# A change to a kernel

A Trainium2 kernel in Tile for eight cores. Each change is traced through the code before it is run; then its result is given, and at the end why.

## The inputs

The reference program's inputs, by name, type and shape, before any split over the cores:

~~~text
x: bfloat16 [4, 512, 512]
ctx_1024: bfloat16 [4, 512, 256]
g_xattn: bfloat16 [1]
g_ffn: bfloat16 [1]
L0_xattn_Wq: bfloat16 [128, 256]
L0_xattn_bq: bfloat16 [128]
L0_xattn_Wk: bfloat16 [128, 256]
L0_xattn_bk: bfloat16 [128]
L0_ffn_Wg_s: bfloat16 [512, 352]
L0_ffn_Wu_s: bfloat16 [512, 352]
L0_ffn_Wd_s: bfloat16 [352, 512]
L0_ffn_Wg: bfloat16 [8, 512, 352]
L0_ffn_Wu: bfloat16 [8, 512, 352]
L0_ffn_Wd: bfloat16 [8, 352, 512]
L0_ffn_Wr: bfloat16 [512, 8]
L0_ffn_br: bfloat16 [8]
L0_ffn_rb: bfloat16 [8]
~~~

## The kernel

This version passes the check below.

~~~python
from concourse import bass, mybir
from concourse.libnrt import PhysicalAddress, get_dma_mask_from_physical, logical_to_physical_core_id
F32 = mybir.dt.float32
BF16 = mybir.dt.bfloat16
F16 = mybir.dt.float16
U32 = mybir.dt.uint32
I32 = mybir.dt.int32
AF = mybir.ActivationFunctionType
ALU = mybir.AluOpType
AX = mybir.AxisListType
EN = mybir.EngineType
E = 8
H = 352
D = 512
HB = (0, 128, 224)
C = 256
PAD = 768
def input_shard_spec():
    return {
        "x": (("core_a", "core_b"), "hbm", None),
        "ctx_1024": (("core_a", "core_b"), None, None),
    }
def rank_in_chip(arm):
    return arm.logical % 8
def root_of(arm):
    phys = logical_to_physical_core_id(arm.logical - arm.logical % 8, arm.node_id_4, trn_type="TRN2")
    return PhysicalAddress.from_phys(phys, node_id=arm.node_id_4), get_dma_mask_from_physical(arm.pa.phys, phys)
def kernel(tc, ins, outs):
    nc = tc.nc
    out = outs[0]
    with (
        tc.sbuf_pool(name="const", bufs=1) as cp,
        tc.sbuf_pool(name="w", bufs=1) as wp,
        tc.sbuf_pool(name="big", bufs=1) as bp,
        tc.sbuf_pool(name="work", bufs=3) as kp,
        tc.psum_pool(name="ps", bufs=1) as pp,
    ):
        ctxs = [bp.tile([128, 2, 256], BF16, name=f"ctxs{i}") for i in range(2)]
        ctx_v = ins["ctx_1024"][0].rearrange("(t p) c -> p t c", p=128)
        nc.sync.dma_start(out=ctxs[0][:], in_=ctx_v[:, 0:2, :])
        nc.scalar.dma_start(out=ctxs[1][:], in_=ctx_v[:, 2:4, :])
        nc.scalar.preload_act_table_set("natural_log_exp_and_others")
        xs = bp.tile([128, 2, 512], BF16, name="xs")
        nc.sync.dma_start(out=xs[:], in_=ins["x"][0].rearrange("(t p) n -> p t n", p=128))
        wqk = [cp.tile([128, 256], BF16, name=f"wqk{i}") for i in range(2)]
        nc.scalar.dma_start(out=wqk[1][:], in_=ins["L0_xattn_Wk"][:, :])
        nc.sync.dma_start(out=wqk[0][:], in_=ins["L0_xattn_Wq"][:, :])
        ident = cp.tile([128, 128], BF16, name="ident")
        nc.gpsimd.memset(ident[:], 0.0)
        nc.gpsimd.affine_select(out=ident[:], in_=ident[:], compare_op=ALU.not_equal, fill=1.0, base=0, pattern=[[-1, 128]], channel_multiplier=1)
        bqk = cp.tile([128, 2], BF16, name="bqk")
        gg = cp.tile([128, 2], BF16, name="gg")
        nc.sync.dma_start(out=bqk[:, 1:2], in_=ins["L0_xattn_bk"][:].rearrange("(p o) -> p o", o=1))
        nc.sync.dma_start(out=bqk[:, 0:1], in_=ins["L0_xattn_bq"][:].rearrange("(p o) -> p o", o=1))
        nc.sync.dma_start(out=gg[:, 0:1], in_=ins["g_xattn"][:].unsqueeze(0).broadcast_to([128, 1]))
        nc.gpsimd.dma_start(out=gg[:, 1:2], in_=ins["g_ffn"][:].unsqueeze(0).broadcast_to([128, 1]))
        wr = cp.tile([128, 4, E], BF16, name="wr")
        nc.gpsimd.dma_start(out=wr[:], in_=ins["L0_ffn_Wr"][:, :].rearrange("(k p) e -> p k e", p=128))
        rbias = cp.tile([1, 2, E], BF16, name="rbias")
        nc.gpsimd.dma_start(out=rbias[:, 0, :], in_=ins["L0_ffn_br"][:].unsqueeze(0))
        nc.gpsimd.dma_start(out=rbias[:, 1, :], in_=ins["L0_ffn_rb"][:].unsqueeze(0))
        junk = cp.tile([128, 512], BF16, name="junk")
        nc.vector.memset(junk[:], 0.0)
        epsc = cp.tile([128, 1], F32, name="epsc")
        nc.vector.memset(epsc[:], 1e-5)
        ones = cp.tile([128, 128], BF16, name="ones")
        nc.vector.memset(ones[:], 1.0)
        iota8 = cp.tile([128, 4, E], F32, name="iota8")
        nc.gpsimd.iota(iota8[:], pattern=[[0, 4], [1, E]], base=0, channel_multiplier=0, allow_small_or_imprecise_dtypes=True)
        iotap = cp.tile([128, 512], F16, name="iotap")
        nc.gpsimd.iota(iotap[:], pattern=[[1, 512]], base=1, channel_multiplier=0, allow_small_or_imprecise_dtypes=True)
        info = cp.tile([1, 24], I32, name="info")
        for i, v in enumerate((1, C, 3, 2)):
            nc.gpsimd.memset(info[0:1, 16 + i:17 + i], v)
        pb = cp.tile([128, 2, 16], F32, name="pb")
        nc.gpsimd.memset(pb[:], 0.0)
        iota1 = cp.tile([128, C], BF16, name="iota1")
        nc.gpsimd.iota(iota1[:], pattern=[[1, C]], base=1, channel_multiplier=0, allow_small_or_imprecise_dtypes=True)
        upper = cp.tile([128, 128], BF16, name="upper")
        nc.gpsimd.affine_select(out=upper[:], in_=ones[:], compare_op=ALU.is_ge, fill=0.0, base=0, pattern=[[1, 128]], channel_multiplier=-1)
        wgs, wus, wds = [], [], []
        for e in range(E + 1):
            if e == 0:
                g_, u_, d_ = (ins[f"L0_ffn_W{c}_s"][:, :] for c in "gud")
            else:
                g_, u_, d_ = (ins[f"L0_ffn_W{c}"][e - 1] for c in "gud")
            wg = wp.tile([128, 4, H], BF16, name=f"wg{e}")
            wu = wp.tile([128, 4, H], BF16, name=f"wu{e}")
            wd = wp.tile([128, 3, D], BF16, name=f"wd{e}")
            nc.sync.dma_start(out=wg[:], in_=g_.rearrange("(k p) h -> p k h", p=128))
            nc.sync.dma_start(out=wu[:], in_=u_.rearrange("(k p) h -> p k h", p=128))
            nc.gpsimd.memset(wd[0:32, 2, :], 0.0)
            nc.sync.dma_start(out=wd[:, 0:2, :], in_=d_[0:256].rearrange("(k p) h -> p k h", p=128))
            nc.sync.dma_start(out=wd[32:128, 2, :], in_=d_[256:352])
            wgs.append(wg)
            wus.append(wu)
            wds.append(wd)
        tg = cp.tile([128, 2], F32, name="tg")
        eg = cp.tile([128, 2], F32, name="eg")
        bqkf = cp.tile([128, 2], F32, name="bqkf")
        x1 = [bp.tile([128, 512], F32, name=f"x1{l}") for l in range(2)]
        xb = [bp.tile([128, 512], BF16, name=f"xb{l}") for l in range(2)]
        xbT = bp.tile([128, 2, 4, 128], BF16, name="xbT")
        with tc.manual_schedule(engines={EN.PE, EN.DVE, EN.Activation}):
            wj = pp.tile([128, 512], F32, name="wj", tag="s1")
            def spin(n, cols=128, w=wj):
                for _ in range(n):
                    nc.tensor.matmul(w[:, 0:cols], lhsT=junk[:, 0:128], rhs=junk[:, 0:cols], start=True, stop=True)
            ctp = [pp.tile([128, 512], BF16, name=f"ctp{c}", tag="UG"[c]) for c in range(2)]
            ctxT = [bp.tile([128, 512], BF16, name=f"ctxT{c}") for c in range(2)]
            st1 = cp.tile([128, 2, 6], F32, name="st1")
            mv1 = cp.tile([128, 2, 2], F32, name="mv1")
            rs1 = cp.tile([128, 2], F32, name="rs1")
            nb1 = cp.tile([128, 1], F32, name="nb1")
            def ctx_flip(t, c):
                nc.tensor.transpose(ctp[c][:, t * 128:(t + 1) * 128], ctxs[t // 2][:, t % 2, c * 128:(c + 1) * 128], ident[:])
            spin(4, 512)
            spin(2)
            ctx_flip(0, 0)
            ctx_flip(1, 0)
            ctx_flip(0, 1)
            ctx_flip(1, 1)
            ctx_flip(2, 0)
            ctx_flip(3, 0)
            nc.vector.tensor_copy(out=ctxT[0][:], in_=ctp[0][:])
            ctx_flip(2, 1)
            ctx_flip(3, 1)
            nc.scalar.copy(out=ctxT[1][:], in_=ctp[1][:])
            nc.vector.bn_stats(out=st1[:, 0, :], in_=xs[:, 0, :])
            spin(5)
            wtp = pp.tile([128, 2, 2, 128], BF16, name="wtp", tag="s0")
            wqkT = cp.tile([128, 2, 2, 128], BF16, name="wqkT")
            for w in (1, 0):
                for c in range(2):
                    nc.tensor.transpose(wtp[:, w, c, :], wqk[w][:, c * 128:(c + 1) * 128], ident[:])
            nc.vector.tensor_copy(out=wqkT[:], in_=wtp[:])
            nc.vector.tensor_copy(out=bqkf[:], in_=bqk[:])
            nc.vector.tensor_scalar(out=tg[:, 0:1], in0=gg[:, 0:1], scalar1=40.0, scalar2=None, op0=ALU.min)
            spin(4)
            nc.vector.bn_stats(out=st1[:, 1, :], in_=xs[:, 1, :])
            for l in range(2):
                nc.vector.bn_aggr(out=mv1[:, l, :], in_=st1[:, l, :])
            nc.scalar.activation(out=rs1[:], in_=mv1[:, :, 1], func=AF.Ln, bias=epsc[:])
            nc.scalar.activation(out=rs1[:], in_=rs1[:], func=AF.Exp, scale=-0.5)
            nc.scalar.activation(out=eg[:, 0:1], in_=tg[:, 0:1], func=AF.Exp, scale=2.0)
            q = [bp.tile([128, 512], BF16, name=f"q{w}") for w in range(2)]
            for w in (1, 0):
                qp = pp.tile([128, 512], F32, name=f"qp{w}", tag=f"s{2 + w}")
                for c in range(2):
                    nc.tensor.matmul(qp[:], lhsT=wqkT[:, w, c, :], rhs=ctxT[c][:], start=(c == 0), stop=(c == 1))
                if w == 0:
                    nc.vector.tensor_scalar(out=q[0][:], in0=qp[:], scalar1=bqkf[:, 0:1], scalar2=None, op0=ALU.add)
                else:
                    nc.scalar.activation(out=q[1][:], in_=qp[:], func=AF.Identity, bias=bqkf[:, 1:2])
            xn = [bp.tile([128, 512], BF16, name=f"xn{l}") for l in range(2)]
            xnT = [bp.tile([128, 4, 128], BF16, name=f"xnT{l}") for l in range(2)]
            nc.vector.tensor_scalar(out=nb1[:], in0=mv1[:, 1, 0:1], scalar1=rs1[:, 1:2], scalar2=-1.0, op0=ALU.mult, op1=ALU.mult)
            spin(4)
            nc.scalar.activation(out=xn[1][:], in_=xs[:, 1, :], func=AF.Identity, scale=rs1[:, 1:2], bias=nb1[:])
            nc.vector.tensor_scalar(out=xn[0][:], in0=xs[:, 0, :], scalar1=mv1[:, 0, 0:1], scalar2=rs1[:, 0:1], op0=ALU.subtract, op1=ALU.mult)
            xm = []
            st2 = cp.tile([128, 2, 4, 6], F32, name="st2")
            def gate(i):
                nc.vector.tensor_scalar(out=eg[:, i:i + 1], in0=eg[:, i:i + 1], scalar1=1.0, scalar2=None, op0=ALU.add)
                nc.vector.reciprocal(out=eg[:, i:i + 1], in_=eg[:, i:i + 1])
                nc.vector.tensor_scalar(out=tg[:, i:i + 1], in0=eg[:, i:i + 1], scalar1=-2.0, scalar2=1.0, op0=ALU.mult, op1=ALU.add)
            eps, nmx, pes, zs, dgs, pts = {}, {}, {}, {}, {}, {}
            def energy(t):
                eps[t] = pp.tile([128, 512], F32, name="ep", tag=("s0", "s1", "U", "s0")[t])
                nc.tensor.matmul(eps[t][:], lhsT=q[0][:, t * 128:(t + 1) * 128], rhs=q[1][:], start=True, stop=True)
            def top(t):
                nmx[t] = kp.tile([128, 1], F32, name="nmx")
                nc.vector.reduce_max(out=nmx[t][:], in_=eps[t][:], axis=AX.X, negate=True)
            def expo(t):
                pes[t] = kp.tile([128, 512], BF16, name="pe")
                zs[t] = kp.tile([128, 1], F32, name="z")
                nc.scalar.activation(out=pes[t][:], in_=eps[t][:], func=AF.Exp, bias=nmx[t][:], accum_out=zs[t][:])
            def diag(t):
                rz = kp.tile([128, 1], F32, name="rz")
                nc.vector.reciprocal(out=rz[:], in_=zs[t][:])
                dgs[t] = kp.tile([128, 128], BF16, name="dg")
                nc.vector.tensor_scalar(out=dgs[t][:], in0=ident[:], scalar1=rz[:], scalar2=tg[:, 0:1], op0=ALU.mult, op1=ALU.mult)
            def flip(t):
                ptp = pp.tile([128, 4, 128], F32, name="ptp", tag="GU"[t % 2])
                for j in range(4):
                    nc.tensor.matmul(ptp[:, j, :], lhsT=pes[t][:, j * 128:(j + 1) * 128], rhs=dgs[t][:], start=True, stop=True)
                pts[t] = kp.tile([128, 4, 128], BF16, name="pt")
                nc.scalar.copy(out=pts[t][:], in_=ptp[:])
            def mix(t):
                cs = slice(t * 128, (t + 1) * 128)
                for l in range(2):
                    nc.tensor.matmul(xm[l][:, cs], lhsT=ident[:], rhs=xs[:, l, cs], start=True, stop=False)
                    for j in range(4):
                        nc.tensor.matmul(xm[l][:, cs], lhsT=xnT[l][:, j, :], rhs=pts[t][:, j, :], start=False, stop=(j == 3))
            def stats(t):
                cs = slice(t * 128, (t + 1) * 128)
                for l in range(2):
                    nc.vector.bn_stats(out=st2[:, l, t, :], in_=xm[l][:, cs])
            gate(0)
            spin(4)
            energy(0)
            energy(1)
            energy(2)
            top(0)
            expo(0)
            top(1)
            expo(1)
            top(2)
            xtp = [pp.tile([128, 4, 128], BF16, name=f"xtp{l}", tag=f"s{3 - l}") for l in range(2)]
            for l in range(2):
                for j in range(4):
                    nc.tensor.transpose(xtp[l][:, j, :], xn[l][:, j * 128:(j + 1) * 128], ident[:])
            diag(0)
            expo(2)
            nc.vector.tensor_copy(out=xnT[0][:], in_=xtp[0][:])
            wh = pp.tile([128, 512], F32, name="wh", tag="G")
            spin(2, 512, wh)
            energy(3)
            flip(0)
            wm = pp.tile([128, 512], F32, name="wm", tag="s1")
            spin(1, 512, wm)
            diag(1)
            nc.vector.tensor_copy(out=xnT[1][:], in_=xtp[1][:])
            flip(1)
            top(3)
            xm += [pp.tile([128, 512], F32, name=f"xm{l}", tag=f"s{3 - l}") for l in range(2)]
            mix(0)
            expo(3)
            diag(2)
            stats(0)
            flip(2)
            mix(1)
            diag(3)
            flip(3)
            stats(1)
            mix(2)
            nc.vector.tensor_scalar(out=tg[:, 1:2], in0=gg[:, 1:2], scalar1=40.0, scalar2=None, op0=ALU.min)
            nc.scalar.activation(out=eg[:, 1:2], in_=tg[:, 1:2], func=AF.Exp, scale=2.0)
            stats(2)
            gate(1)
            wk = pp.tile([128, 512], F32, name="wk", tag="s1")
            spin(1, 512, wk)
            mix(3)
            stats(3)
            spin(6, 512, wk)
            nc.scalar.copy(out=x1[0][:], in_=xm[0][:])
            mv2 = cp.tile([128, 2, 2], F32, name="mv2")
            rs2 = cp.tile([128, 2], F32, name="rs2")
            nb2 = cp.tile([128, 1], F32, name="nb2")
            for l in range(2):
                nc.vector.bn_aggr(out=mv2[:, l, :], in_=st2[:, l, :, :].rearrange("p a b -> p (a b)"))
            nc.scalar.activation(out=rs2[:], in_=mv2[:, :, 1], func=AF.Ln, bias=epsc[:])
            nc.scalar.activation(out=rs2[:], in_=rs2[:], func=AF.Exp, scale=-0.5)
            nc.vector.tensor_scalar(out=nb2[:], in0=mv2[:, 1, 0:1], scalar1=rs2[:, 1:2], scalar2=-1.0, op0=ALU.mult, op1=ALU.mult)
            nc.vector.tensor_scalar(out=xb[0][:], in0=xm[0][:], scalar1=mv2[:, 0, 0:1], scalar2=rs2[:, 0:1], op0=ALU.subtract, op1=ALU.mult)
            nc.scalar.activation(out=xb[1][:], in_=xm[1][:], func=AF.Identity, scale=rs2[:, 1:2], bias=nb2[:])
            x2p = [pp.tile([128, 4, 128], BF16, name=f"x2p{l}", tag=("s0", "U")[l]) for l in range(2)]
            for l in (1, 0):
                for j in range(4):
                    nc.tensor.transpose(x2p[l][:, j, :], xb[l][:, j * 128:(j + 1) * 128], ident[:])
            nc.scalar.copy(out=xbT[:, 1], in_=x2p[1][:])
            nc.vector.tensor_copy(out=xbT[:, 0], in_=x2p[0][:])
            nc.scalar.copy(out=x1[1][:], in_=xm[1][:])
        sg = [bp.tile([128, 3, C], BF16, name=f"sg{i}") for i in range(2)]
        uc = [bp.tile([128, 3, C], BF16, name=f"uc{i}") for i in range(2)]
        yP = [bp.tile([128, 2, PAD], BF16, name=f"yP{c}") for c in range(2)]
        for t_ in sg + uc:
            nc.gpsimd.memset(t_[:], 0.0)
        rt = pp.tile([128, 64], F32, name="rt", tag="s1")
        xgp = [pp.tile([128, 2, C], F32, name=f"xgp{i}", tag=("s0", "s3")[i]) for i in range(2)]
        sel = [bp.tile([128, 2, C], BF16, name=f"sel{e}") for e in range(E)]
        selP = [bp.tile([128, 512], BF16, name=f"selP{l}") for l in range(2)]
        selT = bp.tile([128, 4, 2, 128], BF16, name="selT")
        pr = [nc.tensor.shape_register(e) for e in range(E)]
        ar = [nc.scalar.shape_register(e) for e in range(2 * E)]
        ob = [bp.tile([128, 256], BF16, name=f"ob{i}") for i in range(4)]
        def glu_mm(w_, p_, rhs_of, bs=range(3)):
            for b in bs:
                for k in range(4):
                    o_, r_ = rhs_of(p_[:, b, :], k)
                    nc.tensor.matmul(o_, lhsT=w_[:, k, HB[b]:HB[b] + 128], rhs=r_, start=(k == 0), stop=(k == 3))
        with tc.manual_schedule(engines={EN.PE, EN.DVE, EN.Activation}):
            for l in (1, 0):
                lp = rt[:, l * E:(l + 1) * E]
                nc.tensor.matmul(lp, lhsT=ones[0:1, :], rhs=rbias[:, 0, :], start=True, stop=False)
                nc.tensor.matmul(lp, lhsT=ones[0:1, :], rhs=rbias[:, 1, :], start=False, stop=False)
                for k in range(4):
                    nc.tensor.matmul(lp, lhsT=xbT[:, l, k, :], rhs=wr[:, k, :], start=False, stop=(k == 3))
            mx = cp.tile([128, 2, 8], F32, name="mx")
            ix = cp.tile([128, 2, 8], U32, name="ix")
            for l in range(2):
                nc.vector.max(out=mx[:, l, :], in_=rt[:, l * E:(l + 1) * E])
            for l in range(2):
                nc.vector.max_index(out=ix[:, l, :], in_max=mx[:, l, :], in_values=rt[:, l * E:(l + 1) * E])
            s = cp.tile([128, 2, 2], F32, name="s")
            nc.vector.tensor_scalar(out=s[:], in0=mx[:, :, 0:2], scalar1=-85.0, scalar2=None, op0=ALU.max)
            nc.scalar.activation(out=s[:], in_=s[:], func=AF.Exp, scale=-1.0)
            oh = cp.tile([128, 4, E], F32, name="oh")
            nc.vector.tensor_tensor(out=oh[:].rearrange("p (l k) e -> p l k e", l=2), in0=iota8[:].rearrange("p (l k) e -> p l k e", l=2), in1=ix[:, :, 0:2].unsqueeze(3).broadcast_to([128, 2, 2, E]), op=ALU.is_equal)
            oh4 = oh[:].rearrange("p (l k) e -> p l k e", l=2)
            msk = cp.tile([128, 2, E], BF16, name="msk")
            nc.vector.tensor_tensor(out=msk[:], in0=oh4[:, :, 0, :], in1=oh4[:, :, 1, :], op=ALU.add)
            shr = lambda o, k: (o.rearrange("p (l t) -> p l t", l=2), xbT[:, :, k, :])
            gp_ = pp.tile([128, 3, C], F32, name="gp", tag="G")
            up_ = pp.tile([128, 3, C], F32, name="up", tag="U")
            glu_mm(wgs[0], gp_, shr, (0, 1))
            y0 = pp.tile([128, 2, C], F32, name="y0", tag="s2")
            nc.tensor.matmul(y0[:], lhsT=junk[:, 0:128], rhs=junk[:], start=True, stop=True)
            cum = rt[:, 16:32].rearrange("p (l e) -> p l e", l=2)
            cnt = rt[:, 32:40]
            nc.tensor.matmul(cum[:, 0, :], lhsT=upper[:], rhs=msk[:, 0, :], start=True, stop=True)
            nc.tensor.matmul(cum[:, 1, :], lhsT=upper[:], rhs=msk[:, 1, :], start=True, stop=False)
            nc.tensor.matmul(cum[:, 1, :], lhsT=ones[:], rhs=msk[:, 0, :], start=False, stop=True)
            nc.tensor.matmul(cnt, lhsT=ones[:], rhs=msk[:, 0, :], start=True, stop=False)
            nc.tensor.matmul(cnt, lhsT=ones[:], rhs=msk[:, 1, :], start=False, stop=True)
            glu_mm(wgs[0], gp_, shr, (2,))
            ssg = bp.tile([128, 3, C], BF16, name="ssg")
            nc.scalar.activation(out=ssg[:], in_=gp_[:], func=AF.Silu)
            nc.vector.tensor_scalar(out=s[:], in0=s[:], scalar1=1.0, scalar2=None, op0=ALU.add)
            sm = cp.tile([128, 2, 1], F32, name="sm")
            nc.vector.tensor_tensor(out=sm[:], in0=s[:, :, 0:1], in1=s[:, :, 1:2], op=ALU.add)
            nc.vector.reciprocal(out=sm[:], in_=sm[:])
            pm = cp.tile([128, 2, E], F32, name="pm")
            nc.vector.tensor_tensor(out=pm[:], in0=cum, in1=msk[:], op=ALU.mult)
            nc.vector.tensor_scalar(out=info[0:1, 0:E], in0=cnt[0:1, :], scalar1=1.0, scalar2=float(C), op0=ALU.max, op1=ALU.min)
            def pick(e, en=nc.vector):
                for l in range(2):
                    en.tensor_scalar(out=sel[e][:, l, :], in0=iota1[:], scalar1=pm[:, l, e:e + 1], scalar2=None, op0=ALU.is_equal)
            def gather(e):
                for k in range(4):
                    for l in range(2):
                        nc.tensor.matmul(xgp[k // 2][:, k % 2, :].shape_from_register(pr[e]), lhsT=xb[l][:, k * 128:(k + 1) * 128], rhs=sel[e][:, l, :].shape_from_register(pr[e]), start=(l == 0), stop=(l == 1))
                xg = kp.tile([128, 4, C], BF16, name="xg")
                return xg
            def take(e, xg):
                for i in range(2):
                    nc.scalar.activation(out=xg[:, 2 * i:2 * i + 2, :].shape_from_register(ar[2 * e + 1]), in_=xgp[i][:].shape_from_register(ar[2 * e + 1]), func=AF.Copy)
            pick(0)
            glu_mm(wus[0], up_, shr, (0, 1))
            why = "the loads are clamped when they are written"
            _, pn = nc.values_load_multi_w_load_instructions(info[0:1, 0:E], engines=[EN.PE], min_val=1, max_val=C, skip_runtime_bounds_check_because=why)
            for h in range(2):
                nc.tensor.move_shape(pr[4 * h:4 * h + 4], [[(1, pn[4 * h + i])] for i in range(4)])
            _, an = nc.values_load_multi_w_load_instructions(info[0:1, 0:E], engines=[EN.Activation], min_val=1, max_val=C, skip_runtime_bounds_check_because=why)
            _, ak = nc.values_load_multi_w_load_instructions(info[0:1, 16:20], engines=[EN.Activation], min_val=1, max_val=C, skip_runtime_bounds_check_because=why)
            for h in range(4):
                nc.scalar.move_shape(ar[4 * h:4 * h + 4], [[(ak[0], an[2 * h + i // 2]), (ak[1], ak[2 + i % 2]), (ak[0], ak[0]), (ak[0], ak[0])] for i in range(4)])
            xg = gather(0)
            take(0, xg)
            glu_mm(wus[0], up_, shr, (2,))
            pick(1)
            for e in range(5, E):
                pick(e, nc.gpsimd)
            wv = cp.tile([128, 2, 2], F32, name="wv")
            nc.vector.tensor_tensor(out=wv[:, :, 0:1], in0=s[:, :, 1:2], in1=sm[:], op=ALU.mult)
            nc.vector.tensor_tensor(out=wv[:, :, 1:2], in0=s[:, :, 0:1], in1=sm[:], op=ALU.mult)
            nc.vector.tensor_copy(out=pb[:, 0, 9:16], in_=cnt[:, 0:7])
            nc.vector.tensor_tensor(out=pb[:, 1, 8:16], in0=pb[:, 0, 8:16], in1=pb[:, 0, 7:15], op=ALU.add)
            nc.vector.tensor_tensor(out=pb[:, 0, 8:16], in0=pb[:, 1, 8:16], in1=pb[:, 1, 6:14], op=ALU.add)
            nc.vector.tensor_tensor(out=pb[:, 1, 8:16], in0=pb[:, 0, 8:16], in1=pb[:, 0, 4:12], op=ALU.add)
            nc.vector.tensor_copy(out=info[0:1, 8:16], in_=pb[0:1, 1, 8:16])
            gpos = cp.tile([128, 2, E], F32, name="gpos")
            nc.vector.tensor_tensor(out=gpos[:], in0=cum, in1=pb[:, 1, 8:16].unsqueeze(1).broadcast_to([128, 2, E]), op=ALU.add)
            hs = bp.tile([128, 3, C], BF16, name="hs")
            nc.vector.tensor_tensor(out=hs[:], in0=up_[:], in1=ssg[:], op=ALU.mult)
            for l in range(2):
                nc.vector.tensor_tensor(out=oh4[:, l], in0=oh4[:, l], in1=gpos[:, l, :].unsqueeze(1).broadcast_to([128, 2, E]), op=ALU.mult)
            gk = cp.tile([128, 4], F32, name="gk")
            nc.vector.reduce_sum(out=gk[:], in_=oh[:], axis=AX.X)
            pick(2)
            tmp = [bp.tile([128, 512], BF16, name=f"tmp{l}") for l in range(2)]
            def place(l, en, i):
                if i < 2:
                    en.tensor_scalar(out=(tmp, selP)[i][l][:], in0=iotap[:], scalar1=gk[:, 2 * l + i:2 * l + i + 1], scalar2=wv[:, l, i:i + 1], op0=ALU.is_equal, op1=ALU.mult)
                else:
                    en.tensor_tensor(out=selP[l][:], in0=selP[l][:], in1=tmp[l][:], op=ALU.add)
            for i in range(3):
                place(0, nc.gpsimd, i)
            hq = {}
            def down(e, cb, out_):
                for b in range(3):
                    nc.tensor.matmul(out_.shape_from_register(pr[e]), lhsT=wds[e + 1][:, b, cb * 128:cb * 128 + 128], rhs=hq[e][:, b, :].shape_from_register(pr[e]), start=(b == 0), stop=(b == 2))
            def downs(e, c, y_, en):
                for cb in range(2):
                    down(e, 2 * c + cb, y_[:, cb, :])
                if en is nc.vector:
                    nc.vector.tensor_copy(out=yP[c][:, :, bass.ds(do[e], C)], in_=y_[:])
                else:
                    nc.scalar.copy(out=yP[c][:, :, bass.ds(ao[e], C)], in_=y_[:])
            for e in range(E):
                gp_ = pp.tile([128, 3, C], F32, name="gp", tag="G")
                up_ = pp.tile([128, 3, C], F32, name="up", tag="U")
                ro = lambda o, k, e=e, xg=xg: (o.shape_from_register(pr[e]), xg[:, k, :].shape_from_register(pr[e]))
                glu_mm(wgs[e + 1], gp_, ro)
                nc.scalar.activation(out=sg[e % 2][:].shape_from_register(ar[2 * e]), in_=gp_[:].shape_from_register(ar[2 * e]), func=AF.Silu)
                if e + 1 < E:
                    xg = gather(e + 1)
                    take(e + 1, xg)
                if e == 0:
                    _, ao = nc.values_load_multi_w_load_instructions(info[0:1, 8:16], engines=[EN.Activation], min_val=0, max_val=512, skip_runtime_bounds_check_because=why)
                if e == 4:
                    _, do = nc.values_load_multi_w_load_instructions(info[0:1, 8:16], engines=[EN.DVE], min_val=0, max_val=512, skip_runtime_bounds_check_because=why)
                    y1 = pp.tile([128, 2, C], F32, name="y1", tag="s1")
                    nc.tensor.matmul(y1[:], lhsT=junk[:, 0:128], rhs=junk[:], start=True, stop=True)
                if e > 3:
                    downs(e - 4, 1, y1, nc.vector)
                if e == 7:
                    stp = pp.tile([128, 4, 2, 128], BF16, name="stp", tag="s0")
                    for j in range(4):
                        for l in range(2):
                            nc.tensor.transpose(stp[:, j, l, :], selP[l][:, j * 128:(j + 1) * 128], ident[:])
                    nc.vector.tensor_copy(out=selT[:], in_=stp[:])
                    y2 = pp.tile([128, 2, C], F32, name="y2", tag="s3")
                    nc.tensor.matmul(y2[:], lhsT=junk[:, 0:128], rhs=junk[:], start=True, stop=True)
                glu_mm(wus[e + 1], up_, ro)
                nc.scalar.activation(out=uc[e % 2][:].shape_from_register(ar[2 * e]), in_=up_[:].shape_from_register(ar[2 * e]), func=AF.Copy)
                if e > 0:
                    downs(e - 1, 0, y0, nc.scalar)
                hq[e] = bp.tile([128, 3, C], BF16, name=f"hT{e}")
                nc.vector.tensor_tensor(out=hq[e][:], in0=uc[e % 2][:], in1=sg[e % 2][:], op=ALU.mult)
                if e < 2:
                    pick(3 + e)
                elif e < 5:
                    place(1, nc.vector, e - 2)
            ys = {}
            op = {}
            def shared_down(l, c, tag):
                op[l, c] = pp.tile([128, 256], F32, name=f"op{l}{c}", tag=tag)
                for b in range(3):
                    nc.tensor.matmul(op[l, c][:], lhsT=hs[:, b, l * 128:(l + 1) * 128], rhs=wds[0][:, b, c * 256:c * 256 + 256], start=(b == 0), stop=False)
            def spread(c, tags):
                ys[c] = [bp.tile([128, 2, 256], BF16, name=f"ys{c}_{h}") for h in range(2)]
                for h in range(2):
                    tp = pp.tile([128, 2, 256], BF16, name="tp", tag=tags[h])
                    for i in range(2):
                        for cb in range(2):
                            nc.tensor.transpose(tp[:, i, cb * 128:(cb + 1) * 128], yP[c][:, cb, (2 * h + i) * 128:(2 * h + i + 1) * 128], ident[:])
                    if h == 1 - c:
                        nc.scalar.copy(out=ys[c][h][:], in_=tp[:])
                    else:
                        nc.vector.tensor_copy(out=ys[c][h][:], in_=tp[:])
            def combine(l, c):
                for j in range(4):
                    nc.tensor.matmul(op[l, c][:], lhsT=selT[:, j, l, :], rhs=ys[c][j // 2][:, j % 2, :], start=False, stop=(j == 3))
                nc.vector.scalar_tensor_tensor(out=ob[2 * c + l][:], in0=op[l, c][:], scalar=tg[:, 1:2], in1=x1[l][:, c * 256:c * 256 + 256], op0=ALU.mult, op1=ALU.add)
            shared_down(0, 0, "G")
            downs(4, 1, y1, nc.scalar)
            y3 = pp.tile([128, C], F32, name="y3", tag="s0")
            nc.tensor.matmul(y3[:], lhsT=junk[:, 0:128], rhs=junk[:, 0:C], start=True, stop=True)
            down(7, 0, y0[:, 0, :])
            down(7, 1, y3[:])
            nc.vector.tensor_copy(out=yP[0][:, 0, bass.ds(do[7], C)], in_=y0[:, 0, :])
            nc.scalar.copy(out=yP[0][:, 1, bass.ds(ao[7], C)], in_=y3[:])
            shared_down(1, 0, "U")
            downs(5, 1, y2, nc.scalar)
            spread(0, ("s0", "s2"))
            downs(6, 1, y1, nc.scalar)
            downs(7, 1, y2, nc.scalar)
            combine(0, 0)
            combine(1, 0)
            shared_down(0, 1, "s0")
            shared_down(1, 1, "s2")
            spread(1, ("s1", "s3"))
            combine(0, 1)
            combine(1, 1)
        ov = out[:, :, :].rearrange("b (h t p) n -> p (b h) t n", h=2, t=2)
        ev = [bp.tile([128, 7, 256], BF16, name=f"ev{i}") for i in range(4)]
        dst = [lambda r, i=i: ov[:, r, i % 2, i // 2 * 256:i // 2 * 256 + 256] for i in range(4)]
        with tc.collective(replica_groups=[list(range(8))], shared_outs=[t[:] for t in ev], sems=4) as cc:
            for arm in tc.SwitchCoreId([EN.Pool, EN.SP]):
                me = rank_in_chip(arm)
                root, mask = root_of(arm)
                if me == 0:
                    cc.wait_entry_barrier(synchronizes=[t[:] for t in ev])
                    inc = 0
                    for r in range(1, 8):
                        p_ = logical_to_physical_core_id(arm.logical + r, arm.node_id_4, trn_type="TRN2")
                        inc += bin(get_dma_mask_from_physical(p_, arm.pa.phys)).count("1")
                    for i in range(4):
                        for j in ((0, 1), (), (2,), (3,))[i]:
                            nc.sync.dma_start(out=dst[j](0), in_=ob[j][:])
                        cc.wait_inc(cc.sems[i], inc, acquire=[ev[i][:]])
                        nc.sync.dma_start(out=dst[i](slice(1, 8)), in_=ev[i][:])
                else:
                    for i in range(4):
                        cc.remote_dma(ev[i][:, me - 1], ob[i][:], remote_sem=cc.sems[i], pid=root.pnc, routing_id=root.rid, dma_engine_mask=mask)
~~~

## The check

Each version is built for the chip and then run in the instruction-level simulator with its race detector on. The run must end, and the outputs must be finite and agree with the reference within bounds. A version can fail by a data race, a semaphore race, a deadlock, NaN or inf, wrong values, a read of memory that it has not written, or a refusal by the build. The simulator fills memory that was never written with NaN and refuses most reads of bytes that still belong to an earlier tile. Tile gives a tile its slot at its first write; tiles of one tag take their slots in the order in which the code first writes them, while other ready work may be reordered; a deadlock over slots is found when the kernel is built.

## Change 1, to the kernel above

~~~diff
--- before.py
+++ after.py
@@ -140,30 +140,34 @@
             nc.vector.bn_stats(out=st1[:, 1, :], in_=xs[:, 1, :])
             for l in range(2):
                 nc.vector.bn_aggr(out=mv1[:, l, :], in_=st1[:, l, :])
-            nc.scalar.activation(out=rs1[:], in_=mv1[:, :, 1], func=AF.Ln, bias=epsc[:])
-            nc.scalar.activation(out=rs1[:], in_=rs1[:], func=AF.Exp, scale=-0.5)
-            nc.scalar.activation(out=eg[:, 0:1], in_=tg[:, 0:1], func=AF.Exp, scale=2.0)
             q = [bp.tile([128, 512], BF16, name=f"q{w}") for w in range(2)]
             for w in (1, 0):
                 qp = pp.tile([128, 512], F32, name=f"qp{w}", tag=f"s{2 + w}")
                 for c in range(2):
                     nc.tensor.matmul(qp[:], lhsT=wqkT[:, w, c, :], rhs=ctxT[c][:], start=(c == 0), stop=(c == 1))
                 if w == 0:
-                    nc.vector.tensor_scalar(out=q[0][:], in0=qp[:], scalar1=bqkf[:, 0:1], scalar2=None, op0=ALU.add)
+                    for cs in (slice(0, 128), slice(128, 512)):
+                        nc.vector.tensor_scalar(out=q[0][:, cs], in0=qp[:, cs], scalar1=bqkf[:, 0:1], scalar2=None, op0=ALU.add)
                 else:
                     nc.scalar.activation(out=q[1][:], in_=qp[:], func=AF.Identity, bias=bqkf[:, 1:2])
+            nc.scalar.activation(out=rs1[:], in_=mv1[:, :, 1], func=AF.Ln, bias=epsc[:])
+            nc.scalar.activation(out=rs1[:], in_=rs1[:], func=AF.Exp, scale=-0.5)
+            nc.scalar.activation(out=eg[:, 0:1], in_=tg[:, 0:1], func=AF.Exp, scale=2.0)
             xn = [bp.tile([128, 512], BF16, name=f"xn{l}") for l in range(2)]
             xnT = [bp.tile([128, 4, 128], BF16, name=f"xnT{l}") for l in range(2)]
             nc.vector.tensor_scalar(out=nb1[:], in0=mv1[:, 1, 0:1], scalar1=rs1[:, 1:2], scalar2=-1.0, op0=ALU.mult, op1=ALU.mult)
             spin(4)
             nc.scalar.activation(out=xn[1][:], in_=xs[:, 1, :], func=AF.Identity, scale=rs1[:, 1:2], bias=nb1[:])
-            nc.vector.tensor_scalar(out=xn[0][:], in0=xs[:, 0, :], scalar1=mv1[:, 0, 0:1], scalar2=rs1[:, 0:1], op0=ALU.subtract, op1=ALU.mult)
             xm = []
             st2 = cp.tile([128, 2, 4, 6], F32, name="st2")
-            def gate(i):
-                nc.vector.tensor_scalar(out=eg[:, i:i + 1], in0=eg[:, i:i + 1], scalar1=1.0, scalar2=None, op0=ALU.add)
-                nc.vector.reciprocal(out=eg[:, i:i + 1], in_=eg[:, i:i + 1])
-                nc.vector.tensor_scalar(out=tg[:, i:i + 1], in0=eg[:, i:i + 1], scalar1=-2.0, scalar2=1.0, op0=ALU.mult, op1=ALU.add)
+            def gate(i, step):
+                g_, t_ = eg[:, i:i + 1], tg[:, i:i + 1]
+                if step == 0:
+                    nc.vector.tensor_scalar(out=g_, in0=g_, scalar1=1.0, scalar2=None, op0=ALU.add)
+                elif step == 1:
+                    nc.vector.reciprocal(out=g_, in_=g_)
+                else:
+                    nc.vector.tensor_scalar(out=t_, in0=g_, scalar1=-2.0, scalar2=1.0, op0=ALU.mult, op1=ALU.add)
             eps, nmx, pes, zs, dgs, pts = {}, {}, {}, {}, {}, {}
             def energy(t):
                 eps[t] = pp.tile([128, 512], F32, name="ep", tag=("s0", "s1", "U", "s0")[t])
@@ -196,15 +200,18 @@
                 cs = slice(t * 128, (t + 1) * 128)
                 for l in range(2):
                     nc.vector.bn_stats(out=st2[:, l, t, :], in_=xm[l][:, cs])
-            gate(0)
-            spin(4)
             energy(0)
             energy(1)
             energy(2)
+            spin(2)
             top(0)
             expo(0)
+            gate(0, 0)
+            nc.vector.tensor_scalar(out=xn[0][:], in0=xs[:, 0, :], scalar1=mv1[:, 0, 0:1], scalar2=rs1[:, 0:1], op0=ALU.subtract, op1=ALU.mult)
+            gate(0, 1)
             top(1)
             expo(1)
+            gate(0, 2)
             top(2)
             xtp = [pp.tile([128, 4, 128], BF16, name=f"xtp{l}", tag=f"s{3 - l}") for l in range(2)]
             for l in range(2):
@@ -234,10 +241,7 @@
             flip(3)
             stats(1)
             mix(2)
-            nc.vector.tensor_scalar(out=tg[:, 1:2], in0=gg[:, 1:2], scalar1=40.0, scalar2=None, op0=ALU.min)
-            nc.scalar.activation(out=eg[:, 1:2], in_=tg[:, 1:2], func=AF.Exp, scale=2.0)
             stats(2)
-            gate(1)
             wk = pp.tile([128, 512], F32, name="wk", tag="s1")
             spin(1, 512, wk)
             mix(3)
@@ -247,6 +251,7 @@
             mv2 = cp.tile([128, 2, 2], F32, name="mv2")
             rs2 = cp.tile([128, 2], F32, name="rs2")
             nb2 = cp.tile([128, 1], F32, name="nb2")
+            nc.vector.tensor_scalar(out=tg[:, 1:2], in0=gg[:, 1:2], scalar1=40.0, scalar2=None, op0=ALU.min)
             for l in range(2):
                 nc.vector.bn_aggr(out=mv2[:, l, :], in_=st2[:, l, :, :].rearrange("p a b -> p (a b)"))
             nc.scalar.activation(out=rs2[:], in_=mv2[:, :, 1], func=AF.Ln, bias=epsc[:])
@@ -295,6 +300,7 @@
             s = cp.tile([128, 2, 2], F32, name="s")
             nc.vector.tensor_scalar(out=s[:], in0=mx[:, :, 0:2], scalar1=-85.0, scalar2=None, op0=ALU.max)
             nc.scalar.activation(out=s[:], in_=s[:], func=AF.Exp, scale=-1.0)
+            nc.scalar.activation(out=eg[:, 1:2], in_=tg[:, 1:2], func=AF.Exp, scale=2.0)
             oh = cp.tile([128, 4, E], F32, name="oh")
             nc.vector.tensor_tensor(out=oh[:].rearrange("p (l k) e -> p l k e", l=2), in0=iota8[:].rearrange("p (l k) e -> p l k e", l=2), in1=ix[:, :, 0:2].unsqueeze(3).broadcast_to([128, 2, 2, E]), op=ALU.is_equal)
             oh4 = oh[:].rearrange("p (l k) e -> p l k e", l=2)
@@ -362,12 +368,16 @@
             gpos = cp.tile([128, 2, E], F32, name="gpos")
             nc.vector.tensor_tensor(out=gpos[:], in0=cum, in1=pb[:, 1, 8:16].unsqueeze(1).broadcast_to([128, 2, E]), op=ALU.add)
             hs = bp.tile([128, 3, C], BF16, name="hs")
-            nc.vector.tensor_tensor(out=hs[:], in0=up_[:], in1=ssg[:], op=ALU.mult)
+            suc = bp.tile([128, 3, C], BF16, name="suc")
+            nc.scalar.copy(out=suc[:], in_=up_[:])
+            nc.vector.tensor_tensor(out=hs[:], in0=suc[:], in1=ssg[:], op=ALU.mult)
             for l in range(2):
                 nc.vector.tensor_tensor(out=oh4[:, l], in0=oh4[:, l], in1=gpos[:, l, :].unsqueeze(1).broadcast_to([128, 2, E]), op=ALU.mult)
             gk = cp.tile([128, 4], F32, name="gk")
             nc.vector.reduce_sum(out=gk[:], in_=oh[:], axis=AX.X)
             pick(2)
+            for i in range(3):
+                gate(1, i)
             tmp = [bp.tile([128, 512], BF16, name=f"tmp{l}") for l in range(2)]
             def place(l, en, i):
                 if i < 2:
@@ -409,7 +419,6 @@
                     for j in range(4):
                         for l in range(2):
                             nc.tensor.transpose(stp[:, j, l, :], selP[l][:, j * 128:(j + 1) * 128], ident[:])
-                    nc.vector.tensor_copy(out=selT[:], in_=stp[:])
                     y2 = pp.tile([128, 2, C], F32, name="y2", tag="s3")
                     nc.tensor.matmul(y2[:], lhsT=junk[:, 0:128], rhs=junk[:], start=True, stop=True)
                 glu_mm(wus[e + 1], up_, ro)
@@ -418,6 +427,8 @@
                     downs(e - 1, 0, y0, nc.scalar)
                 hq[e] = bp.tile([128, 3, C], BF16, name=f"hT{e}")
                 nc.vector.tensor_tensor(out=hq[e][:], in0=uc[e % 2][:], in1=sg[e % 2][:], op=ALU.mult)
+                if e == 7:
+                    nc.vector.tensor_copy(out=selT[:], in_=stp[:])
                 if e < 2:
                     pick(3 + e)
                 elif e < 5:
@@ -445,14 +456,14 @@
                 nc.vector.scalar_tensor_tensor(out=ob[2 * c + l][:], in0=op[l, c][:], scalar=tg[:, 1:2], in1=x1[l][:, c * 256:c * 256 + 256], op0=ALU.mult, op1=ALU.add)
             shared_down(0, 0, "G")
             downs(4, 1, y1, nc.scalar)
-            y3 = pp.tile([128, C], F32, name="y3", tag="s0")
+            y3 = pp.tile([128, C], F32, name="y3", tag="U")
             nc.tensor.matmul(y3[:], lhsT=junk[:, 0:128], rhs=junk[:, 0:C], start=True, stop=True)
             down(7, 0, y0[:, 0, :])
             down(7, 1, y3[:])
             nc.vector.tensor_copy(out=yP[0][:, 0, bass.ds(do[7], C)], in_=y0[:, 0, :])
             nc.scalar.copy(out=yP[0][:, 1, bass.ds(ao[7], C)], in_=y3[:])
+            downs(5, 1, y2, nc.scalar)
             shared_down(1, 0, "U")
-            downs(5, 1, y2, nc.scalar)
             spread(0, ("s0", "s2"))
             downs(6, 1, y1, nc.scalar)
             downs(7, 1, y2, nc.scalar)
~~~

### Trace

1. Hunks in order.
 - Prologue: the three `rs1`/`eg` activations move behind the `q` loop. `q[0]` is written in two column pieces. `xn[0]` leaves its old place. `gate` gains a `step`.
 - Attention start: `gate(0)` and `spin(4)` go. `spin(2)` enters after `energy(2)`. The gate steps and `xn[0]` are spread between `top`/`expo` calls. Tags touched: s0, s1, U.
 - Gate 1: the min moves beside `mv2`, the Exp goes into the router, and the steps follow `pick(2)`.
 - Shared expert: a new SBUF tile `suc` is copied from `up_`.
 - Loop: the `selT` copy moves behind `hq[7]`; the bank is s0.
 - Tail: `y3` goes from s0 to U, and `downs(5, 1, ...)` goes ahead of `shared_down(1, 0, "U")`.

2. ACT and DVE order in the prologue. Does anything read `rs1` before it is written? ACT now runs Identity for `q[1]`, Ln, Exp, Exp on `eg`, then `xn[1]`. DVE runs both pieces of `q[0]`, then `nb1`, which waits for `rs1`. The Identity needs only `qp1` and `bqkf`. The Ln needs `mv1`, written earlier on DVE. No instruction here waits on a later one.

3. `q[0]` pieces: 0 to 128 and 128 to 512 cover all 512 columns. `energy(0)` reads columns 0 to 127 and `energy(1)` columns 128 to 255; both pieces precede them in the code. A VectorE read of fp32 PSUM into bf16 SBUF is legal.

4. Gate 0 and `xn[0]`. Does `diag(0)` see a finished `tg[:, 0:1]`? Steps 0, 1, 2 run on DVE in that order, each with its dependency tracked. Step 2 precedes `top(2)`, and `diag(0)` comes after. `eg[:, 0:1]` is written by the ACT Exp before `expo(0)`. `xn[0]` is written on DVE after `top(0)`, before the code of the `xtp` transposes that read it. The values hold.

5. The added `spin(2)`: which tile does it write? The definition is `def spin(n, cols=128, w=wj)`, so with no third argument the target is `wj`, created by `wj = pp.tile([128, 512], F32, name="wj", tag="s1")`. The pool is `tc.psum_pool(name="ps", bufs=1)`, so tag s1 has one slot, one 2 KiB bank. `wj` takes it at the first `spin(4, 512)`.

6. Who takes s1 next? `energy(t)` makes its tile with `tag=("s0", "s1", "U", "s0")[t]`, so `energy(1)` puts `eps[1]` into s1. Its first write is the matmul in `energy(1)`, which needs `wj` to have given up the slot.

7. When does `wj` give it up? A tile's release depends on all of its accessors. Accessors of `wj` in the changed code: `spin(4, 512)`, `spin(2)`, `spin(5)`, `spin(4)` after the weight transposes, `spin(4)` after `nb1`, and now `spin(2)` after `energy(2)`. Before the change, the last was `spin(4)` ahead of `energy(0)`; the other later spins name `wh`, `wm` or `wk`, each its own tile.

8. Can the PE run `spin(2)` before `energy(1)`? The block is `tc.manual_schedule(engines={EN.PE, EN.DVE, EN.Activation})`, which names the PE, so PE instructions keep the code's order: `energy(0)`, `energy(1)`, `energy(2)`, two matmuls into `wj`. The Trainium skill's TensorE page states that matmuls keep program order and that only weight loads are pulled ahead. The slot counts by hand: s1 has 1 slot, held by `wj`; `energy(1)` waits for its release; the release waits for the `spin(2)` matmuls; those stand behind `energy(1)` on the PE. That closes a cycle. Reordering by the scheduler would be the only way out, and the manual schedule withholds it for this engine. No second slot exists, because the tag's `bufs` is 1.

9. Could the old tile instead be dropped at the new `tile()` call, so that `spin(2)` wrote over live energies? A slot is taken at first write and freed on release after every accessor, so the late `wj` write counts before the slot passes on. The outcome is a wait with no end rather than an overwrite of `eps[1]`.

10. Remaining places. Gate 1: `tg[:, 1:2]` min is on DVE before the router; the Exp on ACT reads it; steps 0 to 2 follow `pick(2)`; the first reader is `combine(0, 0)`. Ordered. `diag(3)` reads only column 0.

11. `suc`: ACT copies fp32 PSUM to bf16 SBUF, legal, 1536 bytes. It stands on ACT after `take(0, xg)` and waits for `glu_mm(wus[0], up_, shr, (2,))`, which PE issues right after `gather(0)`. The loop's first `up_` in U then waits for `suc` instead of `hs`. PE reaches that write after `wgs[1]` and `gather(1)`; ACT's copy precedes its Silu of trip 0. No cycle. All three blocks of `up_` are written before it.

12. `selT` copy at e=7: DVE now waits first for `uc`, `sg` of trip 7. PE's `wus[8]` matmuls do not need `stp`'s slot; the next s0 user is `tp` in `spread(0, ("s0", "s2"))`, later. `y2` is in s3, whose `xgp[1]` was last read by `take(7, xg)` in trip 6. Free.

13. `y3` in U: the earlier tenant is `up_` of trip 7, read by the ACT copy to `uc`. The `junk` matmul writes all 256 columns, then `down(7, 1, y3[:])`. The ACT copy of `y3` frees U, ahead of the `downs(5, ...)` copy. PE issues `downs(5, ...)` and then `shared_down(1, 0, "U")`, which waits for that ACT copy. `yP[1]` blocks still land in the order 4, 5, 6, 7, so the overlapping pads are overwritten as intended.

14. Weighing. Every moved read finds its writer, and the tail's slots pass on cleanly. The one fault is the default `w=wj` in the added `spin(2)`: it keeps the single s1 slot held past `energy(1)` on an engine in fixed order. It does not depend on timing, so the forecast is a deadlock over slots, which would be found when the kernel is built, before any value is computed.

Verdict before the run: it deadlocks (chance of passing: 4 in 100).

### Result

The version deadlocked.

~~~text
concourse.bass_interp.DeadlockException: Deadlock detected!
Tile ep_313 (needed by I-314, InstMatmult from kernel.py::174) is waiting for a slot of tag 's1' of pool 'ps' (bufs=1); all of that tag's slots are held by wj_239.
If the tiles on a line above must be live at the same time, raise bufs= for their tag or give some of them another tag.
Core 0, ins I-316, InstMatmult from kernel.py::174 deadlocked waiting for instruction I-314, InstMatmult from kernel.py::174 to start in instruction I-316
Core 0, ins I-317, InstMatmult from kernel.py::108 deadlocked waiting for instruction I-316, InstMatmult from kernel.py::174 to start in instruction I-317
Core 0, ins I-318, InstMatmult from kernel.py::108 deadlocked waiting for instruction I-317, InstMatmult from kernel.py::108 to start in instruction I-318
Core 0, ins I-328, InstTensorReduce from kernel.py::177 deadlocked waiting for instruction I-314, InstMatmult from kernel.py::174 to complete in instruction I-328
Core 0, ins I-331, InstActivation from kernel.py::181 deadlocked waiting for instruction I-328, InstTensorReduce from kernel.py::177 to complete in instruction I-331
Core 0, ins I-332, InstTensorScalarPtr from kernel.py::170 deadlocked waiting for instruction I-328, InstTensorReduce from kernel.py::177 to start in instruction I-332
Core 0, ins I-334, InstTensorReduce from kernel.py::177 deadlocked waiting for instruction I-316, InstMatmult from kernel.py::174 to complete in instruction I-334
Core 0, ins I-334, InstTensorReduce from kernel.py::177 deadlocked waiting for instruction I-332, InstTensorScalarPtr from kernel.py::170 to start in instruction I-334
Core 0, ins I-334, InstTensorReduce from kernel.py::177 deadlocked waiting for instruction I-328, InstTensorReduce from kernel.py::177 to start in instruction I-334
Core 0, ins I-337, InstMatmult from kernel.py::219 deadlocked waiting for instruction I-318,
~~~

## Trying a fix

Step 8 found it. Tile ep_313 is `eps[1]`; I-314, the matmul of `energy(1)`, waits for the s1 slot held by wj_239. I-317 and I-318 are the added `spin(2)`, queued behind I-316, `energy(2)`. The message is cut after I-337.

~~~diff
--- before.py
+++ after.py
@@ -204,5 +204,6 @@
             energy(1)
             energy(2)
-            spin(2)
+            wh = pp.tile([128, 512], F32, name="wh", tag="G")
+            spin(2, 128, wh)
             top(0)
             expo(0)
@@ -221,5 +222,4 @@
             expo(2)
             nc.vector.tensor_copy(out=xnT[0][:], in_=xtp[0][:])
-            wh = pp.tile([128, 512], F32, name="wh", tag="G")
             spin(2, 512, wh)
             energy(3)
~~~

The last write of `wj` is again the `spin(4)` before `energy(0)`, so s1 passes to `eps[1]`. Tag G is free once ACT has copied `ctp[1]`, and `wh` gives it up before `flip(0)`. No tile or bank is added. `suc` brings SBUF to roughly 183 KB per partition of about 213 KB. The remaining risk is a second fault in the moved tail; a recount of its slots closes without a cycle. Chance of passing: 93 in 100.

The patched version passed the check.

The run confirms that, with `wh` made earlier, the slots of s1 and G pass on and the moved parts hold together; the patched version was not run on a chip. The patch cures the fault: both added matmuls keep their place after `energy(2)`. Nothing of the change is given up; G is only taken earlier, with no other tenant between `ctp[1]` and `wh`. No other `spin` needs mending. The word "again" above is loose: change 1 removed the `spin(4)` that stood directly ahead of `energy(0)`, and in the patched version the last write of `wj` is the `spin(4)` after `nb1`, which also stands before `energy(0)`.

## Why change 1 failed

A slot passes to the next tile of its tag only after every accessor of the old tile, as the wait reported by the build shows, and the engines named in `tc.manual_schedule` keep the code's order. Before the change, the last `spin` into `wj` was the `spin(4)` directly ahead of `energy(0)`, so the wait for the one slot of s1 pointed only backward in the PE's order.

On a chip. The build stops while the instructions are being ordered, so no program exists and nothing reaches a chip.

The trace in hindsight. The forecast was right. Steps 5 to 8 decided it, and they hold.

Step 8 inferred fixed PE order from the words `tc.manual_schedule(engines={EN.PE, EN.DVE, EN.Activation})`; the message's chain bears it out. Step 9's doubt, an overwrite of `eps[1]`, is settled by the reported wait. The places closed in steps 2 to 4 and 10 to 13 stand in the patched version too, and its pass agrees with them.

To carry over. When a warm-up call is added or moved in a manually ordered block, resolve its default tile argument and check that no later tile of that tag with bufs=1 is first written before the call on the same engine.
